# Ordering of the chunk stores to the count and hidden tables in the fused first layer of a two-layer GNN kernel

A Trainium2 kernel in raw Bass, reviewed for correctness before it was run.

## The reference

~~~python
import numpy as np
import jax
import jax.numpy as jnp
def _softmax(x, axis=-1):
    return jax.nn.softmax(x, axis=axis)
def _gelu(x):
    return jax.nn.gelu(x, approximate=True)
def _silu(x):
    return jax.nn.silu(x)
def _sigmoid(x):
    return jax.nn.sigmoid(x)
def _layernorm(x, axis=-1, eps=1e-05):
    m = jnp.mean(x, axis=axis, keepdims=True)
    v = jnp.var(x, axis=axis, keepdims=True)
    return (x - m) / jnp.sqrt(v + eps)
def _scatter_add(tgt, idx, src, axis=0):
    return tgt.at[idx].add(src)
def _segment_sum(src, seg, n):
    return jax.ops.segment_sum(src, seg, n)
kernel_name = 'mk_gnn_preln_d2_gnn_r16_502ddf'
def setup_inputs(seed: int=0):
    np.random.seed(seed)
    _w = jnp.asarray
    def _rec_inputs():
        import jax
        import jax.numpy as jnp
        _gk = jax.random.key(seed)
        x = -0.0003713 + 1 * jax.random.normal(jax.random.fold_in(_gk, 1), (6250, 128), jnp.float32)
        _s = jax.random.randint(jax.random.fold_in(_gk, 2), (50000,), 0, 6250, jnp.int32)
        _d = jax.random.randint(jax.random.fold_in(_gk, 3), (50000,), 0, 6250, jnp.int32)
        _loop = jnp.arange(6250, dtype=jnp.int32)
        src = jnp.concatenate([_s, _d, _loop])
        dst = jnp.concatenate([_d, _s, _loop])
        _o = jnp.argsort(dst, stable=True)
        src = src[_o]
        dst = dst[_o]
        edge_type_4 = jax.random.randint(jax.random.fold_in(_gk, 13), (106250,), 0, 4, jnp.int32)
        edge_weight = jax.random.uniform(jax.random.fold_in(_gk, 14), (106250,), jnp.float32, 0.0, 1)
        return (x, src, dst, edge_type_4, edge_weight)
    x, src, dst, edge_type_4, edge_weight = _rec_inputs()
    def _L0_gnn_setup():
        import jax, jax.numpy as jnp
        import numpy as np
        N_NODES = 6250
        N_EDGES = 100000
        D = 128
        key = jax.random.key(seed)
        k1, k2, k3, k4, k5, k6 = jax.random.split(key, 6)
        x = jax.random.normal(k1, (N_NODES, D), dtype=jnp.float32)
        W = jax.random.normal(k2, (D, D), dtype=jnp.float32) * (1.0 / np.sqrt(D))
        b = jax.random.normal(k3, (D,), dtype=jnp.float32) * 0.01
        edge_weight = jax.random.uniform(k4, (N_EDGES,), dtype=jnp.float32)
        src = jax.random.randint(k5, (N_EDGES,), 0, N_NODES, dtype=jnp.int32)
        dst = jnp.sort(jax.random.randint(k6, (N_EDGES,), 0, N_NODES, dtype=jnp.int32))
        return {'x': x, 'W': W, 'b': b, 'edge_weight': edge_weight, 'src': src, 'dst': dst}
    _L0_gnn_all = _L0_gnn_setup()
    _L0_gnn_in = {k: v for k, v in _L0_gnn_all.items() if k in ('W', 'b')}
    del _L0_gnn_all
    def _L1_gnn_setup():
        import jax, jax.numpy as jnp
        import numpy as np
        N_NODES = 3125
        N_EDGES = 40000
        HIDDEN = 128
        EDGE_TYPES = 4
        key = jax.random.key(seed)
        ks = jax.random.split(key, 12)
        H, T = (HIDDEN, EDGE_TYPES)
        s1 = 1.0 / np.sqrt(2 * H)
        s2 = 1.0 / np.sqrt(H)
        return {'x': jax.random.normal(ks[0], (N_NODES, H), dtype=jnp.float32), 'edge_index': jax.random.randint(ks[1], (2, N_EDGES), 0, N_NODES, dtype=jnp.int64), 'edge_type': jax.random.randint(ks[2], (N_EDGES,), 0, T, dtype=jnp.int64), 'W1': jax.random.uniform(ks[3], (T, 2 * H, H), jnp.float32, -s1, s1), 'b1': jax.random.uniform(ks[4], (T, H), jnp.float32, -s1, s1), 'W2': jax.random.uniform(ks[5], (T, H, H), jnp.float32, -s2, s2), 'b2': jax.random.uniform(ks[6], (T, H), jnp.float32, -s2, s2), 'W_ih': jax.random.uniform(ks[7], (3 * H, H), jnp.float32, -s2, s2), 'W_hh': jax.random.uniform(ks[8], (3 * H, H), jnp.float32, -s2, s2), 'b_ih': jax.random.uniform(ks[9], (3 * H,), jnp.float32, -s2, s2), 'b_hh': jax.random.uniform(ks[10], (3 * H,), jnp.float32, -s2, s2)}
    _L1_gnn_all = _L1_gnn_setup()
    _L1_gnn_in = {k: v for k, v in _L1_gnn_all.items() if k in ('W1', 'b1', 'W2', 'b2', 'W_ih', 'W_hh', 'b_ih', 'b_hh')}
    del _L1_gnn_all
    return {'x': x, 'src': src, 'dst': dst, 'edge_type_4': edge_type_4, 'edge_weight': edge_weight, 'L0_gnn_W': _L0_gnn_in['W'], 'L0_gnn_b': _L0_gnn_in['b'], 'L1_gnn_W1': _L1_gnn_in['W1'], 'L1_gnn_b1': _L1_gnn_in['b1'], 'L1_gnn_W2': _L1_gnn_in['W2'], 'L1_gnn_b2': _L1_gnn_in['b2'], 'L1_gnn_W_ih': _L1_gnn_in['W_ih'], 'L1_gnn_W_hh': _L1_gnn_in['W_hh'], 'L1_gnn_b_ih': _L1_gnn_in['b_ih'], 'L1_gnn_b_hh': _L1_gnn_in['b_hh']}
def reference(x, src, dst, edge_type_4, edge_weight, L0_gnn_W, L0_gnn_b, L1_gnn_W1, L1_gnn_b1, L1_gnn_W2, L1_gnn_b2, L1_gnn_W_ih, L1_gnn_W_hh, L1_gnn_b_ih, L1_gnn_b_hh):
    import jax
    import jax.numpy as jnp
    def _L0_gnn_ref(x, W, b, edge_weight, src, dst):
        import jax, jax.numpy as jnp
        import numpy as np
        N_NODES = 6250
        N_EDGES = 100000
        D = 128
        h = x @ W.T + b
        msgs = h[src] * edge_weight[:, None]
        out = jax.ops.segment_sum(msgs, dst, num_segments=N_NODES)
        return out
    def _L1_gnn_ref(x, edge_index, edge_type, W1, b1, W2, b2, W_ih, W_hh, b_ih, b_hh):
        import jax, jax.numpy as jnp
        import numpy as np
        N_NODES = 3125
        N_EDGES = 40000
        HIDDEN = 128
        EDGE_TYPES = 4
        num_nodes = x.shape[0]
        src, dst = (edge_index[0], edge_index[1])
        msg_input = jnp.concatenate([x[src], x[dst]], axis=1)
        n_types = W1.shape[0]
        msgs = jnp.zeros((msg_input.shape[0], x.shape[1]), dtype=x.dtype)
        for t in range(n_types):
            h = jax.nn.relu(msg_input @ W1[t] + b1[t])
            m = h @ W2[t] + b2[t]
            msgs = msgs + jnp.where((edge_type == t)[:, None], m, jnp.zeros((), x.dtype))
        agg = jax.ops.segment_sum(msgs, dst, num_segments=num_nodes)
        gi = agg @ W_ih.T + b_ih
        gh = x @ W_hh.T + b_hh
        i_r, i_z, i_n = jnp.split(gi, 3, axis=1)
        h_r, h_z, h_n = jnp.split(gh, 3, axis=1)
        r = jax.nn.sigmoid(i_r + h_r)
        z = jax.nn.sigmoid(i_z + h_z)
        n = jnp.tanh(i_n + r * h_n)
        return (1.0 - z) * n + z * x
    edge_index = jnp.stack([src, dst])
    h = jnp.maximum(_layernorm(x, axis=-1), 0.0)
    x = x + _L0_gnn_ref(h, L0_gnn_W, L0_gnn_b, edge_weight, src, dst)
    h = jnp.maximum(_layernorm(x, axis=-1), 0.0)
    x = x + _L1_gnn_ref(h, edge_index, edge_type_4, L1_gnn_W1, L1_gnn_b1, L1_gnn_W2, L1_gnn_b2, L1_gnn_W_ih, L1_gnn_W_hh, L1_gnn_b_ih, L1_gnn_b_hh)
    return x
_drawn_inputs = setup_inputs
def setup_inputs(seed=0):
    import zlib
    import numpy as np
    out = dict(_drawn_inputs(seed))
    spreads = {}
    factors = {'L1_gnn_b1': 7.402, 'L1_gnn_b_ih': 8.0, 'L1_gnn_b_hh': 8.0}
    for name, (base, spread) in spreads.items():
        noise = np.random.default_rng([zlib.crc32(name.encode()), seed]).standard_normal(out[name].shape)
        drawn = base * np.exp(spread * noise) if base else spread * noise
        out[name] = jnp.asarray(drawn.astype(out[name].dtype))
    for name, factor in factors.items():
        out[name] = (out[name] * factor).astype(out[name].dtype)
    return out
~~~

## The kernel before

This version failed with a semaphore race:

~~~text
SemaphoreRace: Activation (I-5504) waits for semaphore $166 s_st_h >= 32, which can be met by SP (I-324) (incremented it to 32) and also by SP (I-331) (incremented it to 48): on hardware the wait may pass after either.
~~~

Parts that the change does not touch are left out, as marked.

~~~python
from contextlib import ExitStack
import numpy as np
import concourse.bass as bass
from concourse import mybir
from concourse.alu_op_type import AluOpType as ALU
F32 = mybir.dt.float32
BF16 = mybir.dt.bfloat16
I32 = mybir.dt.int32
ACT = mybir.ActivationFunctionType
AX = mybir.AxisListType.X
P = 128
WIN = 32
GT = 4
PR = 2
GP = GT // PR
NG = 4
UT = GT * NG
CW = 125
LAG = 3
FAR = 1.0e6
EPS = 1e-5
MAGIC = 12582912.0
def gnn_program(nc, x, src, dst, etype, eweight, W0, b0, W1, b1, W2, b2, Wih, Whh, bih, bhh, out):
    N, D = x.shape
    E = src.shape[0]
    T = W1.shape[0]
    KEYS = WIN * T
    NCH = N // CW
    NTILE = -(-E // P)
    NB = -(-NTILE // UT)
    NT = NB * UT
    NBLK = 4
    PB = NT // PR // NBLK
    NCOL = NT + UT
    NW = -(-N // WIN)
    NPAD = NW * WIN
    LASTB = NPAD - WIN
    PIECES = ((0, 16), (16, 32), (32, NCH))
    NPC = len(PIECES)
    assert NBLK * PB * PR == NT and PB <= P
    assert D == P and KEYS == P and NCH * CW == N and CW <= P
    h0_tab = nc.dram_tensor("h0_tab", [N, D], F32).ap()
    p_tab = nc.dram_tensor("p_tab", [N, T * D], F32).ap()
    q_tab = nc.dram_tensor("q_tab", [NPAD, T * D], F32).ap()
    h_tab = nc.dram_tensor("h_tab", [NCH * P, CW], F32).ap()
    c_tab = nc.dram_tensor("c_tab", [NCH * T, CW], F32).ap()
    base_tab = nc.dram_tensor("base_tab", [PB * (NBLK + 1)], I32).ap()
    p_rows = p_tab.rearrange("n (t d) -> (n t) d", t=T)
    q_rows = q_tab.rearrange("n (t d) -> (n t) d", t=T)
    with ExitStack() as ctx:
        def sb(name, shape, dt=F32):
            return ctx.enter_context(nc.sbuf_tensor(name, shape, dt))
        def sem(name):
            return ctx.enter_context(nc.semaphore(name))
# ... lines 55 to 62 left out
        ECOL = NBLK * PR * P
# ... lines 64 to 99 left out
        G = sb("G", [P, NG, GT, D])
# ... lines 101 to 126 left out
        LIN = NCH * D
        x_rows = accs[0:CW, 0:LIN].rearrange("p (c d) -> p c d", d=D)
        TG = [(c, min(4, NCH - c)) for c in range(0, NCH, 4)]
# ... lines 130 to 136 left out
        HALVES = (slice(0, 112), slice(112, CW))
        cntb = sb("cntb", [T + 1, 2, CW])
        g_cnt = cntb[:, 0, :]
        NGRP = NT // GT
        R0, R1 = 11, 12
        FW = D + T
        HR = 8
        NOCT = NT // (NBLK * PR)
        GO = NGRP // NOCT
# ... lines 146 to 165 left out
        pb = [ctx.enter_context(nc.psum_tensor(f"bank{i}", [P, 512], F32)) for i in range(8)]
        s = {n: sem("s_" + n) for n in (
# ... lines 168 to 173 left out
            "swept0 swept1 shift "
            "mid_d mid_a mid_p st_c st_h st_p st_q upd_d upd_a upd_p upd_ld upd_st "
            "iota_set c_var c_sqrt c_nrm c_hT c_h1 c_p c_pe c_q c_qe c_zero "
            "u_agg u_aggc u_gate u_rz u_pre u_tanh u_new u_out u_add").split()}
# ... lines 178 to 193 left out
        MD = Steps("mid_d", "x1 stats mean eps inv twice half rstd h q")
        MA = Steps("mid_a", "sums cnt x1 sqrt hT p zero")
        MP = Steps("mid_p", "agg hT p q")
        UD = Steps("upd_d", "rh pre diff zdiff new out")
        UA = Steps("upd_a", "agg r z n")
        UP = Steps("upd_p", "agg gates outT")
        RING = NG
        def apart(eng):
            eng.nop(nofuse=True)
        OCT = NBLK * PR * P
        n_full = E // OCT
        n_tail = E % OCT
        LR = 96
# ... lines 207 to 217 left out
        EDGES_IN = 3 * 16
        EDGE_BANK = (4, 6, 4, 6, 4, 6)
        iota_p = pb[1][:, 0:P]
        SUM_BANK = (0, 2, 3, 6)
        WLOADS = 4 * 16
        W12_IN = 4 * 16
        def sp_prologue(eng):
# ... lines 225 to 246 left out
            eng.dma_start(q_tab[N:NPAD, :], zrows[0:NPAD - N, :]).then_inc(s["st_q"], 16)
            for k in ("st_c", "st_h", "st_p", "upd_st"):
                eng.sem_inc(s[k], 16)
        def act_prologue(eng):
# ... lines 251 to 283 left out
        def act_edges(eng, arrays):
            for n in arrays:
# ... lines 286 to 289 left out
                HK = NBLK * PR // 2
# ... lines 291 to 521 left out
        X_AGAIN = 2 * NPC * 16
# ... lines 523 to 582 left out
        def l0_dve(eng):
# ... lines 584 to 600 left out
            AHEAD = 2
# ... lines 602 to 637 left out
        def l0_act(eng):
# ... lines 639 to 642 left out
            def chunk(c, pairs, k):
                cols = bass.ds(c * CW, CW)
                if k == 0:
                    sums_in(eng, "acc0", pairs)
                    eng.wait_ge(s["st_c"], c * 16 + 16)
                    MP.wait(eng, "agg", c, 1)
                    MA.done(eng.activation(st[:, 0, 0:CW], acc0[:, cols], ACT.Copy))
                    MA.done(eng.activation(g_cnt[:, :], cnt[:, cols], ACT.Copy))
                if k == 1:
# ... lines 652 to 655 left out
                    MP.wait(eng, "q", c, 1)
                    eng.wait_ge(s["st_h"], c * 16 + 16)
                    MA.done(eng.activation(h1s[:, :], pb[6][:, 256:256 + CW], ACT.Relu))
                if k == 2:
# ... lines 660 to 724 left out
        ALL_STORED = 16 + 16 * NCH
        def l1_pool(eng):
# ... lines 727 to 734 left out
            R = NW * NB * NG
# ... lines 736 to 746 left out
        def l1_sp(eng):
            for k in ("st_p", "st_q", "st_h", "st_c"):
                eng.wait_ge(s[k], ALL_STORED)
            def chunk(c, pairs, k):
# ... lines 751 to 757 left out
            AHEAD = NG // 2
# ... lines 759 to 868 left out
        def l1_pe(eng):
# ... lines 870 to 872 left out
            R = NW * NT // PR
# ... lines 874 to 911 left out
                if k == 0:
                    sums_in(eng, "acc1", pairs)
                    eng.wait_ge(s["upd_ld"], c * 32 + 32)
                    UA.wait(eng, "agg", c, 1)
                    keys = accs[:, bass.ds(c * (CW * T), CW * T)].rearrange("p (n t) -> p t n", t=T)
                    for t in range(T):
                        eng.matmul(pb[6][:, 0:CW], w2[:, t, :], keys[:, t, :], start=(t == 0), stop=False)
                    UP.done(eng.matmul(pb[6][:, 0:CW], b2s[:, :], g_cnt[0:T, :], start=False, stop=True))
                if k == 1:
                    UA.wait(eng, "agg", c)
                    UA.wait(eng, "z", c, 1)
                    UD.wait(eng, "pre", c, 1)
                    for g in range(2):
                        o = pb[6][:, 128 * (g + 1):128 * (g + 1) + CW]
                        eng.matmul(o, wih[:, g, :], agg, start=True, stop=False)
                        eng.matmul(o, whh[:, g, :], h, start=False, stop=True)
                    eng.matmul(pb[7][:, 0:CW], wih[:, 2, :], agg, start=True, stop=True)
                    UP.done(eng.matmul(pb[7][:, 128:128 + CW], whh[:, 2, :], h, start=True, stop=True))
                if k == 2:
                    UD.wait(eng, "new", c)
                    UD.wait(eng, "out", c, 1)
                    UP.done(eng.transpose(pb[7][0:CW, 256:256 + D], gru[:, 4, :], ident[:, :]))
            layer(eng, step, chunk, sweep_start)
        def ready(c):
            return NG * (c + LAG)
        def chunk_at(g, after):
            c, r = divmod(g - after, NG)
            c -= LAG
            return c if r == 0 and 0 <= c < NCH else None
        STEPS0 = NGRP + 17
        STEPS1 = NGRP + 6
        def f0_pool(eng):
            h0_stored(eng)
            eng.wait_ge(s["preT"], 6)
            eng.wait_ge(s["preC"], 1)
            for g in range(NGRP):
                if g >= R0:
                    eng.wait_ge(s["out0"], g - R0 + 1)
                for t in range(GT):
                    k = g * GT + t
                    eng.indirect_dma_start(slot0(g % R0)[:, t, 0:D], None, h0_tab,
                                           bass.IndirectOffsetOnAxis(src_t[:, k:k + 1], 0)).then_inc(s_g0[g % R0], 16)
        D_STATS, A_ROOT, D_NRM, P_TURN, A_HID, P_P, P_Q, A_P, D_Q = 1, 1, 6, 7, 7, 12, 13, 12, 15
        SEEN0, WEIGHED0 = 6, 4
        def f0_dve(eng):
            eng.wait_ge(s["preC"], 4)
            eng.wait_ge(s["tab_c"], len(TG))
            eng.wait_ge(s["xs_pad"], 1)
            eng.tensor_copy(iota_p, iota[:, :]).then_inc(s["iota_set"], 1)
            eng.wait_ge(s["iota_set"], 1)
            h0_stored(eng)
            def hots(g):
                cols, G0 = slice(g * GT, (g + 1) * GT), slot0(g % R0)
                if g >= HR:
                    eng.wait_ge(s["out0"], g - HR + 1)
                eng.tensor_tensor(G0[:, :, D:FW], mid(iota_p[:, 0:T], GT), bcast(typ_t[:, cols], T), ALU.is_equal)
                eng.tensor_tensor(ones_of(g % HR), mid(iota_p[:, 0:CW], GT), bcast(rel_t[:, cols], CW),
                                  ALU.is_equal).then_inc(s["hot0"], 1)
            def variance(c):
                xc, mean_var, var = xs[0:CW, c, 0:D], mv2[0:CW, c % 2, :], mv2[0:CW, c % 2, 1:2]
                eng.wait_ge(s["acc0"], ready(c) // GO)
                if c >= 2:
                    eng.wait_ge(s["c_nrm"], c - 1)
                seq(eng, eng.bn_stats(stats[0:CW, 0, :], xc))
                seq(eng, eng.bn_aggr(mean_var, stats[0:CW, 0, :]))
                eng.tensor_scalar(var, var, EPS, None, ALU.add).then_inc(s["c_var"], 1)
            def normalize(c):
                xc, sq, r = xs[0:CW, c, 0:D], sd2[0:CW, c % 2, :], rs[0:CW, :]
                mean, var = mv2[0:CW, c % 2, 0:1], mv2[0:CW, c % 2, 1:2]
                eng.wait_ge(s["c_var"], c + 1)
                eng.wait_ge(s["c_sqrt"], c + 1)
                seq(eng, eng.reciprocal(r, sq))
                seq(eng, eng.scalar_tensor_tensor(sq, r, var, sq, ALU.mult, ALU.add))
                seq(eng, eng.reciprocal(r, sq))
                if c:
                    eng.wait_ge(s["c_hT"], c)
                eng.tensor_scalar(st[0:CW, 0, P:2 * P], xc, mean, r, ALU.subtract, ALU.mult).then_inc(s["c_nrm"], 1)
            def q_out(c):
                eng.wait_ge(s["c_q"], c + 1)
                eng.wait_ge(s["st_q"], c * 16 + 16)
                eng.tensor_tensor(st[0:CW, 2, :], pb[5][0:CW, :], b1r[0:CW, :], ALU.add).then_inc(s["c_qe"], 1)
            def gather_sums(o, b):
                eng.wait_ge(s["out0"], (o + 1) * GO)
                if o:
                    eng.wait_ge(s["acc0"], o)
                else:
                    eng.wait_ge(s["x_again"], X_AGAIN)
                got = pb[SUM_BANK[o % 4]][0:CW, 0:FW]
                for n, m in ((0, from_t), (1, next_t)):
                    a = xs[0:CW, bass.ds(b + n, 1), :].rearrange("p a f -> p (a f)")
                    ins = eng.scalar_tensor_tensor(a, got, m[:, o:o + 1], a, ALU.mult, ALU.add)
                ins.then_inc(s["acc0"], 1)
            for g in range(-SEEN0, STEPS0):
                if g + SEEN0 < NGRP:
                    hots(g + SEEN0)
                o = (g - GO) // GO
                if (g - GO) % GO == 0 and 0 <= o < NOCT:
                    if o % 4 == 0:
                        first = bases(eng, NT // PR + o, 4, NCH - 1)
                    gather_sums(o, first[o % 4])
                if (c := chunk_at(g, D_NRM)) is not None:
                    normalize(c)
                if (c := chunk_at(g, D_STATS)) is not None:
                    variance(c)
                if (c := chunk_at(g, D_Q)) is not None:
                    q_out(c)
        def f0_act(eng):
            h0_stored(eng)
            eng.wait_ge(s["preT"], 6)
            ZW = -(-(NPAD * T - A0) // NCH)
            def zero(ap):
                eng.activation(ap, nought[0:ap.shape[0], :].to_broadcast([ap.shape[0], ap.shape[1]]), ACT.Copy).then_inc(s["zeroed"], 1)
            def weigh(g):
                G0 = slot0(g % R0)
                eng.wait_ge(s_g0[g % R0], 16 * GT * (g // R0 + 1))
                for t in range(GT):
                    ins = eng.activation(G0[:, t, 0:D], G0[:, t, 0:D], ACT.Copy, scale=w_t[:, g * GT + t:g * GT + t + 1])
                ins.then_inc(s["dv0"], 1)
            def root(c):
                eng.wait_ge(s["c_var"], c + 1)
                if c >= 2:
                    eng.wait_ge(s["c_nrm"], c - 1)
                eng.activation(sd2[0:CW, c % 2, :], mv2[0:CW, c % 2, 1:2], ACT.Sqrt).then_inc(s["c_sqrt"], 1)
            def hidden(c):
                eng.wait_ge(s["c_hT"], c + 1)
                if c >= 2:
                    eng.wait_ge(s["c_q"], c - 1)
                eng.wait_ge(s["st_h"], max(c, 1) * 16)
                eng.wait_ge(s["st_c"], max(c, 1) * 16)
                eng.activation(h1b[:, c % 2, :], pb[4][:, 0:CW], ACT.Relu, scale=2.0)
                eng.activation(cntb[0:T, c % 2, :], pb[4][0:T, 128:128 + CW], ACT.Copy).then_inc(s["c_h1"], 1)
            def p_out(c):
                eng.wait_ge(s["c_p"], c + 1)
                eng.wait_ge(s["st_p"], c * 16 + 16)
                eng.activation(st[0:CW, 1, :], pb[7][0:CW, :], ACT.Copy).then_inc(s["c_pe"], 1)
            def clear(c):
                part_c = accs[:, A0 + c * ZW:min(A0 + (c + 1) * ZW, NPAD * T)]
                eng.activation(part_c, nought[:, :].to_broadcast([P, part_c.shape[1]]), ACT.Copy).then_inc(s["c_zero"], 1)
            for g in range(-WEIGHED0, STEPS0):
                if g + WEIGHED0 < NGRP:
                    weigh(g + WEIGHED0)
                if (c := chunk_at(g, A_HID)) is not None:
                    hidden(c)
                if (c := chunk_at(g, A_ROOT)) is not None:
                    root(c)
                if (c := chunk_at(g, A_P)) is not None:
                    p_out(c)
                    clear(c)
                if g == 0:
                    zero(accs[:, HR * GT * CW:LIN])
                    zero(accs[:, F0 + R0 * GT * FW:A0])
            eng.wait_ge(s["out0"], NGRP)
            zero(accs[:, 0:HR * GT * CW])
            for k in range(R0):
                zero(accs[:, F0 + k * GT * FW:F0 + (k + 1) * GT * FW])
        def f0_pe(eng):
            eng.wait_ge(s["preC"], 6)
            eng.wait_ge(s["sets"], 1)
            eng.wait_ge(s["w12_in"], W12_IN)
            def group(g):
                eng.wait_ge(s["hot0"], g + 1)
                eng.wait_ge(s["dv0"], g + 1)
                o = g // GO
                if g % GO == 0 and o >= 4:
                    eng.wait_ge(s["acc0"], o - 3)
                for t in range(GT):
                    n = g % GO * GT + t
                    ins = eng.matmul(pb[SUM_BANK[o % 4]][0:CW, 0:FW], ones_of(g % HR)[:, t, :], slot0(g % R0)[:, t, :],
                                     start=n == 0, stop=n == GO * GT - 1)
                ins.then_inc(s["out0"], 1)
            def turned(c):
                eng.wait_ge(s["c_nrm"], c + 1)
                if c:
                    eng.wait_ge(s["c_h1"], c)
                eng.transpose(pb[4][:, 0:CW], st[0:CW, 0, P:2 * P], ident[0:CW, 0:CW])
                eng.transpose(pb[4][0:T, 128:128 + CW], xs[0:CW, c, D:FW], ident[0:CW, 0:CW]).then_inc(s["c_hT"], 1)
            def p_rows_of(c):
                eng.wait_ge(s["c_h1"], c + 1)
                if c:
                    eng.wait_ge(s["c_pe"], c)
                eng.matmul(pb[7][0:CW, :], h1b[:, c % 2, :], w1a[:, :, :].rearrange("f t g -> f (t g)"),
                           start=True, stop=True).then_inc(s["c_p"], 1)
            def q_rows_of(c):
                eng.wait_ge(s["c_h1"], c + 1)
                if c:
                    eng.wait_ge(s["c_qe"], c)
                eng.matmul(pb[5][0:CW, :], h1b[:, c % 2, :], w1b[:, :, :].rearrange("f t g -> f (t g)"),
                           start=True, stop=True).then_inc(s["c_q"], 1)
            for g in range(STEPS0):
                if g < NGRP:
                    group(g)
                if (c := chunk_at(g, P_TURN)) is not None:
                    turned(c)
                if (c := chunk_at(g, P_P)) is not None:
                    p_rows_of(c)
                if (c := chunk_at(g, P_Q)) is not None:
                    q_rows_of(c)
        def f0_sp(eng):
            for c in range(NCH):
                eng.wait_ge(s["c_h1"], c + 1)
                eng.dma_start(c_tab[c * T:(c + 1) * T, :], cntb[0:T, c % 2, :]).then_inc(s["st_c"], 16)
                eng.dma_start(h_tab[c * P:(c + 1) * P, :], h1b[:, c % 2, :]).then_inc(s["st_h"], 16)
                eng.wait_ge(s["c_pe"], c + 1)
                for h in (HALVES if c == NCH - 1 else (slice(0, CW),)):
                    eng.dma_start(p_tab[c * CW + h.start:c * CW + h.stop, :], st[h, 1, :]).then_inc(s["st_p"], 16)
                eng.wait_ge(s["c_qe"], c + 1)
                eng.dma_start(q_tab[c * CW:(c + 1) * CW, :], st[0:CW, 2, :]).then_inc(s["st_q"], 16)
        def f1_pool(eng):
            eng.wait_ge(s["out0"], NGRP)
            eng.wait_ge(s["preC"], 5)
            eng.wait_ge(s["st_p"], ALL_STORED + 16)
            for g in range(NGRP):
                if g >= R1:
                    eng.wait_ge(s["sum1"], g - R1 + 1)
                for t in range(GT):
                    k = g * GT + t
                    eng.indirect_dma_start(slot1(g % R1)[:, t, :], None, p_rows,
                                           bass.IndirectOffsetOnAxis(src4_t[:, k:k + 1], 0)).then_inc(s_g1[g % R1], 16)
        def f1_sp(eng):
            for k in ("st_p", "st_q", "st_h", "st_c"):
                eng.wait_ge(s[k], ALL_STORED + (16 if k == "st_p" else 0))
            def windows(g, base):
                if g >= NG:
                    eng.wait_ge(s["exp1"], g - NG + 1)
                for p in range(GP):
                    b = base[g % 2 * GP + p]
                    eng.dma_start(qwin[:, g % NG, p, :], q_rows[bass.ds(b * T, KEYS), :]).then_inc(s_q[g % NG], 16)
            def node_rows(c):
                if c >= 2:
                    eng.wait_ge(s["u_new"], c - 1)
                eng.dma_start(h1b[:, c % 2, :], h_tab[c * P:(c + 1) * P, :]).then_inc(s_ld[c % 2], 16)
                eng.dma_start(cntb[0:T, c % 2, :], c_tab[c * T:(c + 1) * T, :]).then_inc(s_ld[c % 2], 16)
            def finished(c):
                eng.wait_ge(s["u_add"], c + 1)
                eng.dma_start(out[c * CW:(c + 1) * CW, :], o_st[0:CW, :]).then_inc(s["upd_st"], 16)
            for g in range(-2, STEPS1):
                if g + 2 < NGRP:
                    if g % 2 == 0:
                        base = bases(eng, (g + 2) * GP, 2 * GP)
                    windows(g + 2, base)
                if (c := chunk_at(g, -2)) is not None:
                    node_rows(c)
                if (c := chunk_at(g, 5)) is not None:
                    finished(c)
            eng.wait_ge(s["upd_st"], 16 * NCH + 16)
        def f1_dve(eng):
            h0_stored(eng)
            dve_gate_bias(eng)
            def hots(g):
                if g >= NG:
                    eng.wait_ge(s["out1"], g - NG + 1)
                eng.tensor_tensor(hot[:, g % NG], mid(iota_p, GT), bcast(key_t[:, g * GT:(g + 1) * GT], KEYS),
                                  ALU.is_equal).then_inc(s["hot1"], 1)
            def total(g):
                eng.wait_ge(s["exp1"], g + 1)
                eng.wait_ge(s_g1[g % R1], 16 * GT * (g // R1 + 1))
                if g >= 2:
                    eng.wait_ge(s["out1"], g - 1)
                eng.tensor_tensor(rows[:, g % 2], pb[2 + g % 2][:, :].rearrange("p (t d) -> p t d", d=D), slot1(g % R1),
                                  ALU.add).then_inc(s["sum1"], 1)
            d, n_, z, r = gru[:, 4, :], gru[:, 3, :], gru[:, 2, :], gru[:, 1, :]
            def candidate(c):
                eng.wait_ge(s["u_rz"], c + 1)
                if c:
                    eng.wait_ge(s["u_out"], c)
                seq(eng, eng.scalar_tensor_tensor(d, pb[7][:, 128:128 + CW], bg[:, 5:6], r, ALU.add, ALU.mult))
                eng.tensor_tensor(d, pb[7][:, 0:CW], d, ALU.add).then_inc(s["u_pre"], 1)
            def blend(c):
                eng.wait_ge(s["u_tanh"], c + 1)
                seq(eng, eng.tensor_tensor(d, h1b[:, c % 2, :], n_, ALU.subtract))
                seq(eng, eng.tensor_tensor(d, d, z, ALU.mult))
                eng.tensor_tensor(d, d, n_, ALU.add).then_inc(s["u_new"], 1)
            def add_x(c):
                eng.wait_ge(s["u_out"], c + 1)
                eng.wait_ge(s["upd_st"], c * 16 + 16)
                eng.tensor_tensor(o_st[0:CW, :], pb[7][0:CW, 256:256 + D], xs[0:CW, c, 0:D], ALU.add).then_inc(s["u_add"], 1)
            for g in range(-3, STEPS1):
                if g + 3 < NGRP:
                    hots(g + 3)
                if 0 <= g + 1 < NGRP:
                    total(g + 1)
                if (c := chunk_at(g, 4)) is not None:
                    add_x(c)
                if (c := chunk_at(g, 2)) is not None:
                    candidate(c)
                if (c := chunk_at(g, 3)) is not None:
                    blend(c)
                if 0 <= g < NGRP:
                    if g == 0:
                        eng.wait_ge(s["zeroed"], R0 + 3)
                        eng.wait_ge(s["c_zero"], NCH)
                    if g % NG == 0:
                        base = bases(eng, g * GP, NG * GP)
                    eng.wait_ge(s["out1"], g + 1)
                    for p in range(GP):
                        if g or p:
                            eng.wait_ge(s["acc1"], g * GP + p)
                        a = accs[:, bass.ds(base[g % NG * GP + p] * T, KEYS)]
                        eng.tensor_tensor(a, pb[4 + g % 2][:, p * KEYS:(p + 1) * KEYS], a, ALU.add).then_inc(s["acc1"], 1)
        def f1_act(eng):
            eng.activation(tiny[:, 1:2], tiny[:, 0:1], ACT.Sigmoid)
            def hot_copy(g):
                eng.wait_ge(s["tr1"], g + 1)
                if g >= 2:
                    eng.wait_ge(s["exp1"], g - 1)
                eng.activation(hotT[:, g % 2, :], pb[0][:, :], ACT.Copy).then_inc(s["tc1"], 1)
            def relu(g):
                eng.wait_ge(s["sum1"], g + 1)
                eng.activation(rows[:, g % 2], rows[:, g % 2], ACT.Relu).then_inc(s["relu1"], 1)
            def agg_copy(c):
                eng.wait_ge(s["u_agg"], c + 1)
                if c:
                    eng.wait_ge(s["u_gate"], c)
                eng.activation(gru[:, 0, :], pb[6][:, 0:CW], ACT.Copy).then_inc(s["u_aggc"], 1)
            def gates(c):
                eng.wait_ge(s["u_gate"], c + 1)
                if c:
                    eng.wait_ge(s["u_new"], c)
                eng.activation(gru[:, 1, :], pb[6][:, 128:128 + CW], ACT.Sigmoid, bias=brz[:, 0:1])
                eng.activation(gru[:, 2, :], pb[6][:, 256:256 + CW], ACT.Sigmoid, bias=brz[:, 1:2]).then_inc(s["u_rz"], 1)
            def tanh(c):
                eng.wait_ge(s["u_pre"], c + 1)
                if c:
                    eng.wait_ge(s["u_new"], c)
                eng.activation(gru[:, 3, :], gru[:, 4, :], ACT.Tanh, bias=bg[:, 2:3]).then_inc(s["u_tanh"], 1)
            for g in range(-2, STEPS1):
                if g + 2 < NGRP:
                    hot_copy(g + 2)
                if 0 <= g < NGRP:
                    relu(g)
                if (c := chunk_at(g, 0)) is not None:
                    agg_copy(c)
                if (c := chunk_at(g, 1)) is not None:
                    gates(c)
                if (c := chunk_at(g, 2)) is not None:
                    tanh(c)
        def f1_pe(eng):
            eng.wait_ge(s["acc0"], NOCT)
            for k in ("c_h1", "c_pe", "c_qe"):
                eng.wait_ge(s[k], NCH)
            def turn(g):
                eng.wait_ge(s["hot1"], g + 1)
                if g >= 1:
                    eng.wait_ge(s["tc1"], g)
                for t in range(GT):
                    ins = eng.transpose(pb[0][:, t * P:(t + 1) * P], hot[:, g % NG, t, :], ident[:, :])
                ins.then_inc(s["tr1"], 1)
            def expand(g):
                eng.wait_ge(s["tc1"], g + 1)
                eng.wait_ge(s_q[g % NG], 16 * GP * (g // NG + 1))
                if g >= 2:
                    eng.wait_ge(s["sum1"], g - 1)
                for t in range(GT):
                    ins = eng.matmul(pb[2 + g % 2][:, t * D:(t + 1) * D], hotT[:, g % 2, t * P:(t + 1) * P],
                                     qwin[:, g % NG, t // PR, :], start=True, stop=True)
                ins.then_inc(s["exp1"], 1)
            def sums(g):
                eng.wait_ge(s["relu1"], g + 1)
                if g >= 2:
                    eng.wait_ge(s["acc1"], (g - 1) * GP)
                for t in range(GT):
                    p = t // PR
                    ins = eng.matmul(pb[4 + g % 2][:, p * KEYS:(p + 1) * KEYS], rows[:, g % 2, t, :], hot[:, g % NG, t, :],
                                     start=t % PR == 0, stop=t % PR == PR - 1)
                ins.then_inc(s["out1"], 1)
            agg, d = gru[:, 0, :], gru[:, 4, :]
            def agg_of(c):
                eng.wait_ge(s["acc1"], ready(c) * GP)
                eng.wait_ge(s_ld[c % 2], 32 * (c // 2 + 1))
                if c:
                    eng.wait_ge(s["u_rz"], c)
                keys = accs[:, c * CW * T:(c + 1) * CW * T].rearrange("p (n t) -> p t n", t=T)
                for t in range(T):
                    eng.matmul(pb[6][:, 0:CW], w2[:, t, :], keys[:, t, :], start=(t == 0), stop=False)
                eng.matmul(pb[6][:, 0:CW], b2s[:, :], cntb[0:T, c % 2, :], start=False, stop=True).then_inc(s["u_agg"], 1)
            def gates_of(c):
                h = h1b[:, c % 2, :]
                eng.wait_ge(s["u_aggc"], c + 1)
                if c:
                    eng.wait_ge(s["u_add"], c)
                for k in range(2):
                    o = pb[6][:, 128 * (k + 1):128 * (k + 1) + CW]
                    eng.matmul(o, wih[:, k, :], agg, start=True, stop=False)
                    eng.matmul(o, whh[:, k, :], h, start=False, stop=True)
                eng.matmul(pb[7][:, 0:CW], wih[:, 2, :], agg, start=True, stop=True)
                eng.matmul(pb[7][:, 128:128 + CW], whh[:, 2, :], h, start=True, stop=True).then_inc(s["u_gate"], 1)
            def turned(c):
                eng.wait_ge(s["u_new"], c + 1)
                eng.transpose(pb[7][0:CW, 256:256 + D], d, ident[:, :]).then_inc(s["u_out"], 1)
            for g in range(-3, STEPS1):
                if g + 3 < NGRP:
                    turn(g + 3)
                if 0 <= g + 2 < NGRP:
                    expand(g + 2)
                if 0 <= g < NGRP:
                    sums(g)
                if (c := chunk_at(g, 0)) is not None:
                    agg_of(c)
                if (c := chunk_at(g, 1)) is not None:
                    gates_of(c)
                if (c := chunk_at(g, 3)) is not None:
# ... lines 1313 to 1393 left out
_INS = ["x", "src", "dst", "edge_type_4", "edge_weight", "L0_gnn_W", "L0_gnn_b", "L1_gnn_W1", "L1_gnn_b1", "L1_gnn_W2",
        "L1_gnn_b2", "L1_gnn_W_ih", "L1_gnn_W_hh", "L1_gnn_b_ih", "L1_gnn_b_hh"]
def kernel(**inputs):
# ... lines 1397 to 1400 left out
    for name in _INS:
        a = np.ascontiguousarray(inputs[name])
        arrays[f"in_{name}_dram"] = a
        args.append(nc.dram_tensor(f"in_{name}_dram", a.shape, mybir.dt.from_np(a.dtype), kind="ExternalInput").ap())
    out = nc.dram_tensor("out_0_dram", inputs["x"].shape, F32, kind="ExternalOutput").ap()
# ... lines 1406 to 1409 left out
~~~

## The change

The fused first layer keeps two buffers each of hidden activations (`h1b`) and per-type counts (`cntb`), so the Scalar engine can fill chunk c while chunk c-1 is still being stored. The change makes the sync engine wait for the previous chunk's `c_tab` and `h_tab` stores before it issues the next pair. Each value of `st_c` and `st_h` then stands for one known set of finished stores. The Scalar engine's lagged wait, `max(c, 1) * 16`, then has a single meaning.

~~~diff
--- before.py
+++ after.py
@@ -1108,8 +1108,10 @@
                     q_rows_of(c)
         def f0_sp(eng):
             for c in range(NCH):
                 eng.wait_ge(s["c_h1"], c + 1)
+                eng.wait_ge(s["st_c"], c * 16 + 16)
+                eng.wait_ge(s["st_h"], c * 16 + 16)
                 eng.dma_start(c_tab[c * T:(c + 1) * T, :], cntb[0:T, c % 2, :]).then_inc(s["st_c"], 16)
                 eng.dma_start(h_tab[c * P:(c + 1) * P, :], h1b[:, c % 2, :]).then_inc(s["st_h"], 16)
                 eng.wait_ge(s["c_pe"], c + 1)
                 for h in (HALVES if c == NCH - 1 else (slice(0, CW),)):
~~~

## The check

The check is the build for the chip, then a run in the instruction-level simulator with its race detector on. The run must end, and the outputs must be finite and agree with the reference within bounds. The ways it can end:

A. it passes
B. a data race: two accesses to the same memory (SBUF, PSUM or DRAM) that nothing orders, a PSUM bank conflict among them
C. a semaphore race: a wait that different increments can meet, or an increment or clear that is not ordered with a wait and can change what the wait sees
D. deadlock or hang: instructions wait on each other for ever, whether the build finds the cycle, the simulator stops, or the run times out
E. NaN or inf turns up in an output or on the way
F. wrong values: finite, but they differ from the reference by more than the check allows
G. a read of memory that was never written or still holds another tile's data, or an access out of bounds
H. the build refuses the kernel: no space, an operand or instruction that the hardware rules do not allow, or a check of the builder such as low-precision accumulation
I. the chip stops the program with an error

## The review, before the run

**The reported race.** `st_h` starts at 16 from `sp_prologue`, and the store of chunk c raises it to 16(c+2). `hidden(2)` waits for 32, meaning chunk 0 has landed. Before the change, SP could issue chunk 1's store while chunk 0's was in flight, and either could bring the value to 32. The Trainium skill's DMA page says completion is not FIFO per issuing engine and warns against two in-flight DMAs sharing a semaphore.

SP now runs `eng.wait_ge(s["st_h"], c * 16 + 16)` first. At c=1 that is 32, which only chunk 0's store can supply, so the store of chunk 1 is ordered after it. By induction there is never more than one store in flight on `st_h`. The same holds for `st_c`. At c=0 the wait is 16, already met by SP's own `sem_inc`.

**Buffer reuse.** `hidden(c)` rewrites `h1b[:, c % 2]` and `cntb[0:T, c % 2]`.
- Stores through c-2 give 16 + 16(c-1) = 16c, exactly the waited value.
- `c_q >= c-1` covers `q_rows_of(c-2)`, and `p_rows_of(c-2)` stands earlier in the PE stream.

**Deadlock.** The new waits depend only on DMAs SP already issued. Let G = 4(c+3).
- `hidden(c)` at ACT step G+7 needs the store of c-2. SP reaches that store after `q_out(c-3)` at DVE step G+3.
- That needs `q_rows_of(c-3)` at PE step G+1. At DVE step G+3, `hots(G+9)` needs only `out0 >= G+2`. There is no cycle.

**Other DMA semaphores.**
- `st_p`: the store of c follows `p_out(c)`, which waited for all earlier stores. The last chunk's two halves go from 800 to 832. No wait asks for 816; both layer-1 waits ask for `ALL_STORED + 16` = 832.
- `st_q`: `q_out` serializes it in the same way, and the padding store supplies the first 16. The total is 816.
- `s_g0`, `s_g1`, `s_q`, `s_ld`: each slot is refilled only after a consumer that waited for the full earlier count. `s_ld` takes 32 per use and `agg_of` waits `32 * (c // 2 + 1)`.
- `upd_st`: `add_x(c)` waits for the previous output store before `u_add` permits the next.

**Layer hand-over.** SP's `node_rows` overwrites `h1b` and `cntb` only after all stores landed. SP has also seen `c_pe` and `c_qe` reach 50, so the PE reads are finished. `f1_pe` waits for `acc0`, `c_h1`, `c_pe` and `c_qe` before reusing the banks. `zeroed` gets 2 + 1 + 11 = 14 increments against `R0 + 3`.

**PSUM.**
- `pb[4]` alternates between `turned` and `hidden` through `c_h1`.
- `pb[6]` is guarded by `u_aggc` and `u_rz`.
- `pb[7]` is guarded by `u_new`, `u_out` and `u_add`.
- The four sum banks wait for `acc0 >= o-3`.

**Loop ends.** NGRP = 208, NOCT = 104, NCH = 50. `variance(49)` waits for 104 and `agg_of(49)` for 416, both exactly reached. The latest chunk events are steps 223 and 213, inside 225 and 214.

**Chunk readiness.** At chunk 48, 104448 edges have been processed against about 104125 expected below its end. The standard deviation is near 44, so later windows should not touch a chunk being read, provided bases are the first destination of each window.

**Numerics.** The stored rows and tables are unchanged. `scale=2.0` undoes the half left by the reciprocal refinement in `normalize`.

**Least trust.** `rs` is single while `mv2` and `sd2` are double. For most c, `variance(c+1)` waits `c_nrm >= c` before `normalize(c)` rewrites `rs`. No `variance(50)` exists, so `normalize(49)` overwrites `rs` after its last reader with only VectorE program order between them. That is a write after a read on one in-order engine. The Trainium skill's VectorE page describes the hazard for a read after a write, so this should be accepted. The second doubt is the placement of `slot1` and `hot`, whose definitions are not shown and which layer 1 first uses as layer 0 drains.

Chances: A 0.71, B 0.11, C 0.06, D 0.04, E 0.01, F 0.04, G 0.01, H 0.01, I 0.01.

Forecast: A

## The result

The version failed with a data race.

~~~text
RaceCondition: Single-core race (core 0)
WRITE(rs) without proper synchronization with prior op READ(rs) which is DVE instruction #1166, but this WRITE is only synchronized with DVE instructions through #1165.
Prior Instruction I-20804 : DVE TensorScalarPtr wait:S[s_c_hT]>=48 out=[dt.float32@st_set+128:[[1536, 125], [1, 128]]] in=[dt.float32@xs_set+6336:[[6732, 125], [1, 128]], dt.float32@mv2_set:[[4, 125], [1, 1]], dt.float32@rs_set:[[1, 125], [1, 1]]] op0=AluOpType.subtract reverse0=False op1=AluOpType.mult reverse1=False apply_transpose=False is_tensor_scalar_addr=False is_scalar_tensor_tensor=False is_tensor_tensor_scan=False negate_second_output=False  update:S[s_c_nrm]++1
Current Instruction I-20810 : DVE Reciprocal wait:S[s_c_sqrt]>=50 out=[dt.float32@rs_set:[[1, 125], [1, 1]]] in=[dt.float32@sd2_set+1:[[2, 125], [1, 1]]]  update:S[s_step]++1
~~~

## The repair

A later version passed the same check. Against the failing version:

~~~diff
--- before.py
+++ after.py
@@ -974,18 +974,20 @@
                     eng.wait_ge(s["c_nrm"], c - 1)
                 seq(eng, eng.bn_stats(stats[0:CW, 0, :], xc))
                 seq(eng, eng.bn_aggr(mean_var, stats[0:CW, 0, :]))
                 eng.tensor_scalar(var, var, EPS, None, ALU.add).then_inc(s["c_var"], 1)
             def normalize(c):
                 xc, sq, r = xs[0:CW, c, 0:D], sd2[0:CW, c % 2, :], rs[0:CW, :]
                 mean, var = mv2[0:CW, c % 2, 0:1], mv2[0:CW, c % 2, 1:2]
                 eng.wait_ge(s["c_var"], c + 1)
                 eng.wait_ge(s["c_sqrt"], c + 1)
+                if c:
+                    eng.wait_ge(s["c_nrm"], c)
                 seq(eng, eng.reciprocal(r, sq))
                 seq(eng, eng.scalar_tensor_tensor(sq, r, var, sq, ALU.mult, ALU.add))
                 seq(eng, eng.reciprocal(r, sq))
                 if c:
                     eng.wait_ge(s["c_hT"], c)
                 eng.tensor_scalar(st[0:CW, 0, P:2 * P], xc, mean, r, ALU.subtract, ALU.mult).then_inc(s["c_nrm"], 1)
             def q_out(c):
                 eng.wait_ge(s["c_q"], c + 1)
                 eng.wait_ge(s["st_q"], c * 16 + 16)
~~~

## Why

**The fault.** `normalize(c)` keeps its reciprocal in one buffer, `rs`, used by every chunk. Its last instruction reads that buffer as a scalar: `eng.tensor_scalar(st[0:CW, 0, P:2 * P], xc, mean, r, ALU.subtract, ALU.mult).then_inc(s["c_nrm"], 1)`. The next `normalize` overwrites it with `seq(eng, eng.reciprocal(r, sq))`. Both run on VectorE, and the waits `normalize` makes between that read and that write, on `c_var` and `c_sqrt`, do not cover the read.

**Which trips.** The prior instruction in the message waits `S[s_c_hT]>=48`, and the code waits `c`, so it is `normalize(48)`. Its input offset agrees: `xs_set+6336` is 48 rows of 132 columns (`FW = D + T`). The current instruction waits `S[s_c_sqrt]>=50`, and the code waits `c + 1`, so it is `normalize(49)`. Its input `sd2_set+1` is the odd half.

**Why only the last chunk.** `variance(c + 1)` runs at loop step 1 + 4(c + 4), one step before `normalize(c)` at 6 + 4(c + 3). For its own chunk, `variance` does `eng.wait_ge(s["c_nrm"], c - 1)` from chunk 2 on. So `variance(c + 1)` waits for `c_nrm >= c`, which means `normalize(c - 1)` has finished. That wait was placed with the two halves of `mv2`, and it also covers `rs` for c from 1 to 48.

With NCH = 50 there is no `variance(50)`: at step 213 `chunk_at` returns None. VectorE runs `normalize(48)` at step 210, `q_out(46)` at 211 and `normalize(49)` at 214.

**Why the other waits do not help.**
- `c_var >= 50` comes from `variance(49)` at step 209, which knows only `c_nrm >= 48`.
- `c_sqrt >= 50` comes from `root(49)`, which waits for `c_var >= 50` and, on `c_nrm`, for no more than 48.
- `c_q >= 47`, awaited by `q_out(46)`, comes from PE step 209. PE first waits for `c_nrm >= 49` in `turned(48)`, at step 211.
- `c_hT >= 49` would imply `c_nrm >= 49`, but `normalize` waits for it only after both reciprocals have written `rs`.

The detector therefore sees the write ordered after VectorE instruction #1165 and not after #1166, the read.

**The repair.** It adds `eng.wait_ge(s["c_nrm"], c)` under `if c:` before the first reciprocal. For chunk 49 this waits for 49, a value that only the completion of the read in `normalize(48)` can supply. It is a true order between the two accesses and not a way round the check. For c from 1 to 48 it repeats what `variance(c + 1)` already established. It cannot block for ever, since the awaited instruction stands earlier on the same engine. The printed repair has no other changed line, and the later version passed.

**The change under review.** The added waits on `st_c` and `st_h` act on SP's stores and do not touch `rs`. The lines of `normalize` are the same in the version before, whose run reported the semaphore race. The new report does not name that race.

**Not settled.** #1165 is probably the second reciprocal of `normalize(48)`, through `seq`, but that definition is not printed. Whether moving the `c_hT` wait above the reciprocals would also pass was not run.

## On a chip

Harm on a chip is not shown and looks unlikely: the Trainium skill's VectorE page measures stale data for a read after a write with no semaphore, and says nothing of a write after a read. VectorE's queue is in order, and by the step count `q_out(46)` stands between the read and the write. What is shown is only that the checker objects.

## The review in hindsight

The review found the exact place: single `rs`, no `variance(50)`, and `normalize(49)` overwriting it "with only VectorE program order between them". It then dropped it with "That is a write after a read on one in-order engine" and "so this should be accepted", and forecast A.

The step that went wrong took a page's silence about write-after-read on the chip as a statement about the race detector, although the check is a simulator run with that detector on. The code argued the other way. In `variance`, `eng.wait_ge(s["c_nrm"], c - 1)` makes VectorE wait for its own earlier `normalize(c - 2)` before it overwrites the `mv2` half that instruction read, so the kernel does not treat VectorE program order as enough there. Having seen that this same wait protects `rs` for most chunks and not for the last, the review had the missing order in hand and needed only to count it as case B.

The arithmetic on `st_h`, `st_c` and the other DMA semaphores is consistent with the run, whose report is about `rs` alone.

## What to carry to other kernels

A buffer held once, next to neighbours held twice, may be ordered only by a wait meant for the neighbours. Check the last trip, where the step that carried that wait may no longer exist. In this run the race detector counted a write after a read on VectorE as unordered where no semaphore wait covered the read, so program order on that in-order engine is no ground for forecasting a pass. After one reported race is repaired, look for others in lines the repair never touched.
